# A change to a kernel

A Trainium2 kernel in raw Bass. Each change is traced through the code before it is run; then its result is given, and at the end why.

## The reference

~~~python
import numpy as np
import jax
import jax.numpy as jnp
def _softmax(x, axis=-1):
    return jax.nn.softmax(x, axis=axis)
def _gelu(x):
    return jax.nn.gelu(x, approximate=True)
def _silu(x):
    return jax.nn.silu(x)
def _sigmoid(x):
    return jax.nn.sigmoid(x)
def _layernorm(x, axis=-1, eps=1e-05):
    m = jnp.mean(x, axis=axis, keepdims=True)
    v = jnp.var(x, axis=axis, keepdims=True)
    return (x - m) / jnp.sqrt(v + eps)
def _scatter_add(tgt, idx, src, axis=0):
    return tgt.at[idx].add(src)
def _segment_sum(src, seg, n):
    return jax.ops.segment_sum(src, seg, n)
kernel_name = 'mk_cond_resid_d2_seqx_r4_c0d4d3'
def setup_inputs(seed: int=0):
    np.random.seed(seed)
    _w = jnp.asarray
    def _rec_inputs():
        import jax
        import jax.numpy as jnp
        _rk = jax.random.key(seed)
        x = -0.0003929 + 0.9999 * jax.random.normal(jax.random.fold_in(_rk, 1), (64, 64, 256), jnp.float32)
        _lenS = 64 - jax.random.randint(jax.random.fold_in(_rk, 7), (64,), 0, max(1, 64 // 4) + 1, jnp.int32)
        _lenS2 = 64 - jax.random.randint(jax.random.fold_in(_rk, 8), (64,), 0, max(1, 64 // 4) + 1, jnp.int32)
        cond_1024 = 0.00782532 + 1.00527 * jax.random.normal(jax.random.fold_in(_rk, 11), (64, 256), jnp.float32)
        return (x, cond_1024)
    x, cond_1024 = _rec_inputs()
    def _L0_cond_setup():
        import jax, jax.numpy as jnp
        import numpy as np
        EPS = 1e-08
        key = jax.random.key(seed)
        ks = jax.random.split(key, 8)
        B, S, D, H = (8, 512, 256, 256)
        scale = 1.0 / np.sqrt(D)
        return {'input_seq': jax.random.normal(ks[0], (B, S, D), dtype=jnp.float32), 'initial_hidden': jax.random.normal(ks[1], (B, H), dtype=jnp.float32), 'W_f': jax.random.normal(ks[2], (H, D), dtype=jnp.float32) * scale, 'b_f': jnp.zeros((H,), dtype=jnp.float32), 'W_i': jax.random.normal(ks[3], (H, D), dtype=jnp.float32) * scale, 'b_i': jnp.zeros((H,), dtype=jnp.float32), 'W_h': jax.random.normal(ks[4], (H, D), dtype=jnp.float32) * scale, 'b_h': jnp.zeros((H,), dtype=jnp.float32)}
    _L0_cond_all = _L0_cond_setup()
    _L0_cond_in = {k: v for k, v in _L0_cond_all.items() if k in ('W_f', 'b_f', 'W_i', 'b_i', 'W_h', 'b_h')}
    del _L0_cond_all
    def _L1_cond_setup():
        import jax, jax.numpy as jnp
        import numpy as np
        N, T, D, H = (128, 128, 256, 256)
        key = jax.random.key(seed)
        k1, k2, k3, k4 = jax.random.split(key, 4)
        x = jax.random.normal(k1, (N, T, D), dtype=jnp.float32)
        h0 = jax.random.normal(k2, (N, H), dtype=jnp.float32)
        Wx = jax.random.normal(k3, (D, H), dtype=jnp.float32) / np.sqrt(D)
        Wh = jax.random.normal(k4, (H, H), dtype=jnp.float32) / np.sqrt(H)
        b = jnp.zeros((H,), dtype=jnp.float32)
        return {'x': x, 'h0': h0, 'Wx': Wx, 'Wh': Wh, 'b': b}
    _L1_cond_all = _L1_cond_setup()
    _L1_cond_in = {k: v for k, v in _L1_cond_all.items() if k in ('Wx', 'Wh', 'b')}
    del _L1_cond_all
    return {'x': x, 'cond_1024': cond_1024, 'L0_cond_W_f': _L0_cond_in['W_f'], 'L0_cond_b_f': _L0_cond_in['b_f'], 'L0_cond_W_i': _L0_cond_in['W_i'], 'L0_cond_b_i': _L0_cond_in['b_i'], 'L0_cond_W_h': _L0_cond_in['W_h'], 'L0_cond_b_h': _L0_cond_in['b_h'], 'L1_cond_Wx': _L1_cond_in['Wx'], 'L1_cond_Wh': _L1_cond_in['Wh'], 'L1_cond_b': _L1_cond_in['b']}
def reference(x, cond_1024, L0_cond_W_f, L0_cond_b_f, L0_cond_W_i, L0_cond_b_i, L0_cond_W_h, L0_cond_b_h, L1_cond_Wx, L1_cond_Wh, L1_cond_b):
    import jax
    import jax.numpy as jnp
    def _L0_cond_ref(input_seq, initial_hidden, W_f, b_f, W_i, b_i, W_h, b_h):
        import jax, jax.numpy as jnp
        import numpy as np
        EPS = 1e-08
        forget_gate = jax.nn.sigmoid(jnp.einsum('bsd,hd->bsh', input_seq, W_f) + b_f)
        input_gate = jax.nn.sigmoid(jnp.einsum('bsd,hd->bsh', input_seq, W_i) + b_i)
        gate_sum = forget_gate + input_gate + EPS
        forget_norm = forget_gate / gate_sum
        input_norm = input_gate / gate_sum
        candidate = jnp.einsum('bsd,hd->bsh', input_seq, W_h) + b_h
        new_info = input_norm * candidate
        log_ret = jnp.log(forget_norm + EPS)
        log_cumprod = jnp.cumsum(log_ret, axis=1)
        B, _, H = log_cumprod.shape
        padded = jnp.concatenate([jnp.zeros((B, 1, H), dtype=log_cumprod.dtype), log_cumprod], axis=1)
        scaling = jnp.exp(log_cumprod[:, -1:, :] - padded[:, :-1, :])
        hidden = jnp.cumsum(scaling * new_info, axis=1)
        hidden = hidden + jnp.exp(log_cumprod) * initial_hidden[:, None, :]
        return hidden
    def _L1_cond_ref(x, h0, Wx, Wh, b):
        import jax, jax.numpy as jnp
        import numpy as np
        N, T, D, H = (128, 128, 256, 256)
        xp = jnp.einsum('ntd,dh->nth', x, Wx) + b
        def step(prev_h, xp_t):
            next_h = jnp.tanh(xp_t + prev_h @ Wh)
            return (next_h, next_h)
        _, h = jax.lax.scan(step, h0, jnp.swapaxes(xp, 0, 1))
        return jnp.swapaxes(h, 0, 1)
    x = x + _L0_cond_ref(x, cond_1024, L0_cond_W_f, L0_cond_b_f, L0_cond_W_i, L0_cond_b_i, L0_cond_W_h, L0_cond_b_h)
    x = x + _L1_cond_ref(x, cond_1024, L1_cond_Wx, L1_cond_Wh, L1_cond_b)
    return x
_drawn_inputs = setup_inputs
def setup_inputs(seed=0):
    import zlib
    import numpy as np
    out = dict(_drawn_inputs(seed))
    spreads = {'L0_cond_b_f': (0.0, 0.8),
     'L0_cond_b_i': (0.0, 0.8),
     'L0_cond_b_h': (0.0, 0.8),
     'L1_cond_b': (0.0, 0.1)}
    factors = {}
    for name, (base, spread) in spreads.items():
        noise = np.random.default_rng([zlib.crc32(name.encode()), seed]).standard_normal(out[name].shape)
        drawn = base * np.exp(spread * noise) if base else spread * noise
        out[name] = jnp.asarray(drawn.astype(out[name].dtype))
    for name, factor in factors.items():
        out[name] = (out[name] * factor).astype(out[name].dtype)
    return out
~~~

## The kernel

This version passes the check below.

~~~python
from contextlib import ExitStack
import concourse.bass as bass
from concourse import mybir
F32 = mybir.dt.float32
F32R = mybir.dt.float32r
BF16 = mybir.dt.bfloat16
ALU = mybir.AluOpType
ACT = mybir.ActivationFunctionType
P = 128
B = 64
S = 64
D = 256
HALVES = D // P
T = 8
NCH = S // T
COLS = T * B
CH = HALVES * COLS
RING = 4
EPS = 1e-8
def build(nc, x, cond, w_f, b_f, w_i, b_i, w_h, b_h, wx, wh, b_x, out):
    with ExitStack() as ctx:
        def sb(name, shape, dt=F32):
            return ctx.enter_context(nc.sbuf_tensor(name, shape, dt))
        def sem(name):
            return ctx.enter_context(nc.semaphore(name))
        x_rows = sb("x_rows", [P, 2, T // 2 * D])
        o_rows = x_rows
        d_first = x_rows[:, 0, :].rearrange("p (a c) -> p a c", a=2)
        x_hi = sb("x_hi", [P, NCH, HALVES, COLS], F32R)
        x_lo = sb("x_lo", [P, NCH, HALVES, COLS], F32R)
        r_d = sb("r_d", [P, NCH + 1, HALVES, COLS])
        q_s = sb("q_s", [P, NCH, HALVES, COLS])
        den = sb("den", [P, RING, HALVES, COLS])
        suf = sb("suf", [P, 2, HALVES, COLS])
        h_t = sb("h_t", [P, 2, HALVES, COLS])
        w_rows = h_t[:, :, :, :].rearrange("p n a c -> p (n a c)")[:, 0:3 * HALVES * D]\
            .rearrange("p (g a d) -> p g a d", g=3, a=HALVES)
        wt_hi = sb("wt_hi", [P, 3, HALVES, D], F32R)
        wt_lo = sb("wt_lo", [P, 3, HALVES, D], F32R)
        wx_f = sb("wx_f", [P, HALVES, D])
        wx_hi = sb("wx_hi", [P, HALVES, D], F32R)
        wx_lo = sb("wx_lo", [P, HALVES, D], F32R)
        wh_f = sb("wh_f", [P, HALVES, D])
        cond_rows = sb("cond_rows", [B, D])
        bias = sb("bias", [P, 3, HALVES])
        bx_rows = sb("bx_rows", [3, D])
        bx_rest = sb("bx_rest", [3, D])
        bx_part = sb("bx_part", [3, D], BF16)
        bx_part2 = sb("bx_part2", [3, D], BF16)
        bx_3 = sb("bx_3", [3, D], BF16)
        ones = sb("ones", [3, COLS], BF16)
        ident = sb("ident", [P, P])
        first = sb("first", [P, 1])
        ps = ctx.enter_context(nc.psum_tensor("ps", [P, 8, COLS], F32))
        XT, CAND = 4, 6
        x_landed = [sem(f"x_landed{q}") for q in range(2)]
        w_landed = [sem(f"w_landed{g}") for g in range(3)]
        cond_landed = sem("cond_landed")
        wx_landed = sem("wx_landed")
        wh_landed = sem("wh_landed")
        bias_landed = sem("bias_landed")
        bx_landed = sem("bx_landed")
        zeroed = sem("zeroed")
        ident_ready = sem("ident_ready")
        wt_in_psum = sem("wt_in_psum")
        wt_hi_ready = sem("wt_hi_ready")
        wt_lo_ready = sem("wt_lo_ready")
        h0_ready = sem("h0_ready")
        bx_step = sem("bx_step")
        bx_ready = sem("bx_ready")
        xt_in_psum = sem("xt_in_psum")
        x_hi_ready = sem("x_hi_ready")
        x_lo_ready = sem("x_lo_ready")
        gate_in_psum = sem("gate_in_psum")
        gate_ready = sem("gate_ready")
        den_ready = sem("den_ready")
        ln_ready = sem("ln_ready")
        inv_ready = sem("inv_ready")
        u_ready = sem("u_ready")
        r_ready = sem("r_ready")
        ones_ready = sem("ones_ready")
        suf_steps = sem("suf_steps")
        i_inv_ready = sem("i_inv_ready")
        q_ready = sem("q_ready")
        q_last_ready = sem("q_last_ready")
        cand_in_psum = sem("cand_in_psum")
        w_ready = [sem(f"w_ready{a}") for a in range(HALVES)]
        w_first_ready = sem("w_first_ready")
        w_second_ready = sem("w_second_ready")
        cand_moved = sem("cand_moved")
        w_moved_ready = sem("w_moved_ready")
        s_steps = sem("s_steps")
        d_steps = sem("d_steps")
        x_sum_ready = sem("x_sum_ready")
        xd_ready = sem("xd_ready")
        x1_ready = sem("x1_ready")
        x1_hi_ready = sem("x1_hi_ready")
        x1_lo_ready = sem("x1_lo_ready")
        z_in_psum = sem("z_in_psum")
        h_ready = sem("h_ready")
        o_ready = sem("o_ready")
        o_in_psum = sem("o_in_psum")
        o_rows_ready = sem("o_rows_ready")
        o_stored = [sem(f"o_stored{q}") for q in range(2)]
        def chunk_rows(tensor, c):
            return tensor[:, c * T:(c + 1) * T, :].rearrange("b (j k) d -> j b (k d)", j=2)
        def cols(t, n=1):
            return slice(t * B, (t + n) * B)
        def half_cols(th):
            return cols(th * T // 2, T // 2)
        def chunk_of(n):
            return NCH - 1 - n
        CAND_ORDER = [7, 6, 5, 0, 4, 3, 1, 2]
        CAND_BANK = [CAND, CAND, CAND, XT, 0, 2, CAND, 0]
        EARLY_AFTER = {2: 0, 4: 1, 6: 2}
        EARLY = len(EARLY_AFTER)
        MOVED = {4: x_rows[:, 1, :].rearrange("p (a c) -> p a c", a=2), 3: h_t[:, 1], 2: den[:, RING - 1]}
        MOVED_ORDER = list(MOVED)
        block = ctx.enter_context(nc.Block())
        @block.sync
        def _(sp):
            def load_x(n):
                for j in range(2):
                    sp.dma_start(x_rows[j * B:(j + 1) * B, n % 2, :], chunk_rows(x, chunk_of(n))[j])\
                        .then_inc(x_landed[n % 2], 16)
            load_x(0)
            for g, w in enumerate((w_f, w_i)):
                sp.dma_start(w_rows[:, g, :, :], w.rearrange("(a p) d -> p a d", p=P)).then_inc(w_landed[g], 16)
            load_x(1)
            sp.dma_start(w_rows[:, 2, :, :], w_h.rearrange("(a p) d -> p a d", p=P)).then_inc(w_landed[2], 16)
            sp.dma_start(cond_rows[:, :], cond).then_inc(cond_landed, 16)
            sp.dma_start(wx_f[:, :, :], wx.rearrange("(a p) d -> p a d", p=P)).then_inc(wx_landed, 16)
            sp.dma_start(wh_f[:, :, :], wh.rearrange("(a p) d -> p a d", p=P)).then_inc(wh_landed, 16)
            for n in range(2, NCH):
                sp.wait_ge(xt_in_psum, n - 1)
                load_x(n)
            for c in range(NCH):
                sp.wait_ge(o_rows_ready, 2 * c + 2)
                for j in range(2):
                    sp.dma_start(chunk_rows(out, c)[j], o_rows[j * B:(j + 1) * B, c % 2, :])\
                        .then_inc(o_stored[c % 2], 16)
            for q in range(2):
                sp.wait_ge(o_stored[q], 32 * (NCH // 2))
        @block.gpsimd
        def _(pool):
            nc.gpsimd.memset(ident[:, :], 0.0).then_inc(zeroed, 1)
            pool.wait_ge(zeroed, 1)
            nc.gpsimd.affine_select(out=ident[:, :], in_=ident[:, :], compare_op=ALU.not_equal, fill=1.0,
                                    base=0, pattern=[[-1, P]], channel_multiplier=1).then_inc(ident_ready, 1)
            def i_by_den(n):
                pool.wait_ge(inv_ready, n + 1)
                nc.gpsimd.tensor_tensor(q_s[:, chunk_of(n)], q_s[:, chunk_of(n)], den[:, n % RING], ALU.mult)\
                    .then_inc(i_inv_ready, 1)
            def q_chunk(n):
                pool.wait_ge(i_inv_ready, n + 1)
                pool.wait_ge(suf_steps, T * (n + 1))
                nc.gpsimd.tensor_tensor(q_s[:, chunk_of(n)], q_s[:, chunk_of(n)], suf[:, n % 2], ALU.mult)\
                    .then_inc(q_ready, 1)
            def x_sum(c):
                pool.wait_ge(x_lo_ready, NCH)
                if c >= RING:
                    pool.wait_ge(o_ready, 2 * (c - RING) + 2)
                else:
                    pool.wait_ge(i_inv_ready, NCH - RING + c + 1 if c < RING // 2 else NCH)
                    pool.wait_ge(u_ready, NCH - RING + c + 1)
                if c == RING - 1:
                    pool.wait_ge(w_moved_ready, MOVED_ORDER.index(2) + 1)
                nc.gpsimd.tensor_tensor(den[:, c % RING], x_hi[:, c].bitcast(F32), x_lo[:, c].bitcast(F32),
                                        ALU.add).then_inc(x_sum_ready, 1)
            def d_of(c):
                return d_first if c == 0 else r_d[:, c + 1]
            def d_half(c, th):
                for t in range(th * T // 2, (th + 1) * T // 2):
                    if c or t:
                        pool.wait_ge(d_steps, T * c + t)
                    before = d_of(c)[:, :, cols(t - 1)] if t else d_of(c - 1)[:, :, cols(T - 1)]
                    nc.gpsimd.tensor_tensor(d_of(c)[:, :, cols(t)], d_of(c)[:, :, cols(t)], before, ALU.mult)\
                        .then_inc(d_steps, 1)
                pool.wait_ge(x_sum_ready, c + 1)
                pool.wait_ge(d_steps, T * c + (th + 1) * T // 2)
                nc.gpsimd.tensor_tensor(den[:, c % RING, :, half_cols(th)], den[:, c % RING, :, half_cols(th)],
                                        d_of(c)[:, :, half_cols(th)], ALU.add).then_inc(xd_ready, 1)
            def plus_eps(n):
                c = chunk_of(n)
                pool.wait_ge(u_ready, n + 1)
                if c:
                    pool.wait_ge(suf_steps, T * (n + 1))
                nc.gpsimd.tensor_scalar(d_of(c), r_d[:, c + 1], 1.0, EPS, ALU.mult, ALU.add).then_inc(r_ready, 1)
            i_by_den(0)
            for n in range(NCH - 3):
                i_by_den(n + 1)
                q_chunk(n)
                plus_eps(n)
            x_sum(0)
            x_sum(1)
            pool.wait_ge(xt_in_psum, NCH)
            i_by_den(NCH - 1)
            plus_eps(NCH - 1)
            pool.wait_ge(r_ready, NCH - 2)
            pool.wait_ge(h0_ready, 2)
            d_half(0, 0)
            i_by_den(NCH - 2)
            d_half(0, 1)
            plus_eps(NCH - 2)
            pool.wait_ge(r_ready, NCH - 1)
            d_half(1, 0)
            d_half(1, 1)
            q_chunk(NCH - 3)
            plus_eps(NCH - 3)
            pool.wait_ge(r_ready, NCH)
            for c in range(2, NCH):
                x_sum(c)
                d_half(c, 0)
                d_half(c, 1)
        @block.scalar
        def _(act):
            act.wait_ge(ones_ready, 1)
            nc.scalar.activation(first[:, :], first[:, :], ACT.Sigmoid)
            with nc.allow_non_contiguous_dma(reason="three bias vectors of 1 KB"):
                for g, b in enumerate((b_f, b_i, b_h)):
                    act.dma_start(bias[:, g, :], b.rearrange("(a p) -> p a", p=P)).then_inc(bias_landed, 16)
            for j in range(3):
                act.dma_start(bx_rows[j:j + 1, :], b_x.rearrange("(a n) -> a n", a=1)).then_inc(bx_landed, 16)
            def split_x(n):
                act.wait_ge(xt_in_psum, n + 1)
                nc.scalar.activation(x_hi[:, chunk_of(n)], ps[:, XT:XT + 2], ACT.Copy).then_inc(x_hi_ready, 1)
            def split_w(g):
                act.wait_ge(wt_in_psum, g + 1)
                nc.scalar.activation(wt_hi[:, g], ps[:, g].rearrange("p (a h) -> p a h", a=HALVES), ACT.Copy)\
                    .then_inc(wt_hi_ready, 1)
            def sigmoids(n):
                c = chunk_of(n)
                for g in range(2):
                    for a in range(HALVES):
                        act.wait_ge(gate_in_psum, 4 * n + 2 * g + a + 1)
                        to = (r_d[:, c + 1, a], q_s[:, c, a])[g]
                        nc.scalar.activation(to, ps[:, 2 * g + a], ACT.Sigmoid, bias=bias[:, g, a:a + 1])\
                            .then_inc(gate_ready, 1)
            def inverses(n):
                for k in range(n, n + 2):
                    act.wait_ge(den_ready, k + 1)
                    nc.scalar.activation(den[:, k % RING], den[:, k % RING], ACT.Ln).then_inc(ln_ready, 1)
                    if k == n and n + 3 < NCH:
                        split_x(n + 3)
                for k in range(n, n + 2):
                    act.wait_ge(ln_ready, k + 1)
                    nc.scalar.activation(den[:, k % RING], den[:, k % RING], ACT.Exp, scale=-1.0)\
                        .then_inc(inv_ready, 1)
            split_w(0)
            split_x(0)
            split_w(1)
            split_w(2)
            act.wait_ge(wt_in_psum, 4)
            for a in range(HALVES):
                nc.scalar.activation(r_d[:, 0, a, cols(T - 1)], ps[:, 3, cols(a)], ACT.Copy).then_inc(h0_ready, 1)
            act.wait_ge(wx_landed, 16)
            nc.scalar.activation(wx_hi[:, :, :], wx_f[:, :, :], ACT.Copy).then_inc(wt_hi_ready, 1)
            act.wait_ge(bias_landed, 48)
            split_x(1)
            for n in range(0, NCH, 2):
                sigmoids(n)
                if n + 2 < NCH:
                    split_x(n + 2)
                sigmoids(n + 1)
                inverses(n)
            def tanh(c, t):
                if c >= 2 and t == 0:
                    act.wait_ge(o_ready, 2 * (c - 1))
                if c == 1 and t == 0:
                    act.wait_ge(w_moved_ready, MOVED_ORDER.index(3) + 1)
                for a in range(HALVES):
                    act.wait_ge(z_in_psum, HALVES * (T * c + t) + a + 1)
                    nc.scalar.activation(h_t[:, c % 2, a, cols(t)],
                                         ps[:, 4 * (c % 2) + 2 * a + t % 2, cols(t // 2)], ACT.Tanh)\
                        .then_inc(h_ready, 1)
            def split_x1(c, th):
                act.wait_ge(x1_ready, 2 * c + th + 1)
                nc.scalar.activation(x_hi[:, c, :, half_cols(th)], den[:, c % RING, :, half_cols(th)], ACT.Copy)\
                    .then_inc(x1_hi_ready, 1)
            def out_rows(c, part):
                act.wait_ge(o_in_psum, T // 2 * c + 2 * part + 2)
                if c == 1 and part == 0:
                    act.wait_ge(w_moved_ready, MOVED_ORDER.index(4) + 1)
                if c >= 2 and part == 0:
                    act.wait_ge(o_stored[c % 2], 32 * (c // 2))
                banks = slice(4 * (c % 2) + 2 * part, 4 * (c % 2) + 2 * part + 2)
                to = o_rows[:, c % 2, 2 * part * D:2 * (part + 1) * D].rearrange("p (k d) -> p k d", k=2)
                nc.scalar.activation(to, ps[:, banks, D:2 * D], ACT.Copy).then_inc(o_rows_ready, 1)
            def move_candidate(c):
                for a in range(HALVES):
                    m = CAND_ORDER.index(c)
                    act.wait_ge(cand_in_psum, 2 * m + a + 1)
                    nc.scalar.activation(MOVED[c][:, a], ps[:, CAND_BANK[m] + a], ACT.Identity,
                                         bias=bias[:, 2, a:a + 1]).then_inc(cand_moved, 1)
            act.wait_ge(xt_in_psum, NCH)
            move_candidate(4)
            move_candidate(3)
            act.wait_ge(i_inv_ready, NCH - 1)
            act.wait_ge(u_ready, NCH)
            move_candidate(2)
            split_x1(0, 0)
            split_x1(0, 1)
            for c in range(NCH):
                for t in range(T):
                    tanh(c, t)
                    if c + 1 < NCH and t in ((0, 1) if c else (2, 3)):
                        split_x1(c + 1, t % 2)
                    if c and t in (2, 3):
                        out_rows(c - 1, t - 2)
            out_rows(NCH - 1, 0)
            out_rows(NCH - 1, 1)
        @block.vector
        def _(dve):
            def chunk_split(n):
                dve.wait_ge(x_hi_ready, n + 1)
                c = chunk_of(n)
                nc.vector.tensor_tensor(x_lo[:, c], ps[:, XT:XT + 2], x_hi[:, c].bitcast(F32), ALU.subtract)\
                    .then_inc(x_lo_ready, 1)
            def weight_split(g):
                dve.wait_ge(wt_hi_ready, g + 1)
                nc.vector.tensor_tensor(wt_lo[:, g], ps[:, g].rearrange("p (a h) -> p a h", a=HALVES),
                                        wt_hi[:, g].bitcast(F32), ALU.subtract).then_inc(wt_lo_ready, 1)
            def denominator(n):
                c = chunk_of(n)
                dve.wait_ge(gate_ready, 4 * n + 4)
                if n >= RING:
                    dve.wait_ge(i_inv_ready, n - RING + 1)
                nc.vector.scalar_tensor_tensor(den[:, n % RING], r_d[:, c + 1], EPS, q_s[:, c], ALU.add, ALU.add)\
                    .then_inc(den_ready, 1)
            def ratio(n):
                c = chunk_of(n)
                dve.wait_ge(inv_ready, n + 1)
                nc.vector.tensor_tensor(r_d[:, c + 1], r_d[:, c + 1], den[:, n % RING], ALU.mult).then_inc(u_ready, 1)
                dve.wait_ge(u_ready, n + 1)
            def suffix(n, t):
                c = chunk_of(n)
                k = T - 1 - t
                if n >= 2 and k == 0:
                    dve.wait_ge(q_ready, n - 1)
                if n or k:
                    dve.wait_ge(suf_steps, T * n + k)
                after = suf[:, n % 2, :, cols(t + 1)] if t < T - 1 else suf[:, (n + 1) % 2, :, cols(0)]
                nc.vector.scalar_tensor_tensor(suf[:, n % 2, :, cols(t)], r_d[:, c + 1, :, cols(t)], EPS, after,
                                               ALU.add, ALU.mult).then_inc(suf_steps, 1)
            def weighted(m, a):
                dve.wait_ge(cand_in_psum, 2 * m + a + 1)
                c = CAND_ORDER[m]
                if c >= 2:
                    dve.wait_ge(q_ready, NCH - c)
                else:
                    dve.wait_ge(q_last_ready, 3)
                ready = w_ready[a] if c >= 2 else w_second_ready
                nc.vector.scalar_tensor_tensor(q_s[:, c, a], ps[:, CAND_BANK[m] + a], bias[:, 2, a:a + 1], q_s[:, c, a],
                                               ALU.add, ALU.mult).then_inc(ready, 1)
            def weighted_first(th):
                dve.wait_ge(q_last_ready, 1 + th)
                for a in range(HALVES):
                    dve.wait_ge(cand_in_psum, 2 * CAND_ORDER.index(0) + a + 1)
                    nc.vector.scalar_tensor_tensor(q_s[:, 0, a, half_cols(th)],
                                                   ps[:, CAND_BANK[CAND_ORDER.index(0)] + a, half_cols(th)],
                                                   bias[:, 2, a:a + 1], q_s[:, 0, a, half_cols(th)],
                                                   ALU.add, ALU.mult).then_inc(w_first_ready, 1)
            def q_last(c, th=None):
                at = half_cols(th) if th is not None else slice(0, COLS)
                dve.wait_ge(i_inv_ready, NCH - 1 + c)
                dve.wait_ge(suf_steps, T * NCH)
                nc.vector.tensor_tensor(q_s[:, c, :, at], q_s[:, c, :, at], suf[:, chunk_of(c) % 2, :, at], ALU.mult)\
                    .then_inc(q_last_ready, 1)
            def prefix(c, t):
                if c == 0 and t == 0:
                    return
                if c or t > 1:
                    dve.wait_ge(s_steps, T * c + t - 1)
                before = q_s[:, c, :, cols(t - 1)] if t else q_s[:, c - 1, :, cols(T - 1)]
                now = q_s[:, c, :, cols(t)]
                nc.vector.tensor_tensor(now, now, before, ALU.add).then_inc(s_steps, 1)
            def first_layer(c, th):
                dve.wait_ge(s_steps, T * c + (th + 1) * T // 2 - 1)
                dve.wait_ge(xd_ready, 2 * c + th + 1)
                nc.vector.tensor_tensor(den[:, c % RING, :, half_cols(th)], den[:, c % RING, :, half_cols(th)],
                                        q_s[:, c, :, half_cols(th)], ALU.add).then_inc(x1_ready, 1)
            def x1_rest(c, th):
                dve.wait_ge(x1_hi_ready, 2 * c + th + 1)
                nc.vector.tensor_tensor(x_lo[:, c, :, half_cols(th)], den[:, c % RING, :, half_cols(th)],
                                        x_hi[:, c, :, half_cols(th)].bitcast(F32), ALU.subtract)\
                    .then_inc(x1_lo_ready, 1)
            def out_sum(c, th):
                dve.wait_ge(h_ready, HALVES * (T * c + (th + 1) * T // 2))
                if c >= 2 and th == 0:
                    dve.wait_ge(o_in_psum, T // 2 * (c - 1))
                to = suf[:, c % 2].rearrange("p a (k j b) -> p j a k b", j=2, k=T // 2)[:, th]
                x1 = den[:, c % RING, :, half_cols(th)].rearrange("p a (k b) -> p a k b", b=B)
                h = h_t[:, c % 2, :, half_cols(th)].rearrange("p a (k b) -> p a k b", b=B)
                nc.vector.tensor_tensor(to, x1, h, ALU.add).then_inc(o_ready, 1)
            nc.vector.memset(first[:, :], 0.0).then_inc(ones_ready, 1)
            nc.vector.memset(ones[:, :], 1.0).then_inc(ones_ready, 1)
            nc.vector.memset(suf[:, 1, :, cols(0)], 1.0).then_inc(ones_ready, 1)
            weight_split(0)
            chunk_split(0)
            weight_split(1)
            weight_split(2)
            dve.wait_ge(wt_hi_ready, 4)
            nc.vector.tensor_tensor(wx_lo[:, :, :], wx_f[:, :, :], wx_hi[:, :, :].bitcast(F32), ALU.subtract)\
                .then_inc(wt_lo_ready, 1)
            steps = [0]
            def bx(ins):
                steps[0] += 1
                ins.then_inc(bx_step, 1)
                dve.wait_ge(bx_step, steps[0])
            dve.wait_ge(bx_landed, 48)
            dve.wait_ge(ident_ready, 1)
            bx(nc.vector.tensor_copy(bx_part[:, :], bx_rows[:, :]))
            bx(nc.vector.tensor_scalar(bx_3[:, :], bx_part[:, :], ident[0:3, 0:1], None, ALU.mult))
            rest = bx_rows
            for j in (1, 2):
                bx(nc.vector.tensor_tensor(bx_rest[:, :], rest[:, :], bx_part[:, :], ALU.subtract))
                bx(nc.vector.tensor_copy(bx_part[:, :], bx_rest[:, :]))
                bx(nc.vector.tensor_scalar(bx_part2[:, :], bx_part[:, :], ident[0:3, j:j + 1], None, ALU.mult))
                bx(nc.vector.tensor_tensor(bx_3[:, :], bx_3[:, :], bx_part2[:, :], ALU.add))
                rest = bx_rest
            nc.vector.tensor_copy(bx_part[:, :], bx_3[:, :]).then_inc(bx_ready, 1)
            dve.wait_ge(ones_ready, 3)
            def product(m):
                for a in range(HALVES):
                    weighted(m, a)
            def suffixes(n):
                for t in range(T - 1, -1, -1):
                    suffix(n, t)
            chunk_split(1)
            for n in range(0, NCH, 2):
                if n:
                    ratio(n - 2)
                denominator(n)
                if n:
                    suffixes(n - 2)
                if n + 2 < NCH:
                    chunk_split(n + 2)
                denominator(n + 1)
                if n + 3 < NCH:
                    chunk_split(n + 3)
                if n:
                    ratio(n - 1)
                    suffixes(n - 1)
                    product(n // 2 - 1)
            ratio(NCH - 2)
            ratio(NCH - 1)
            suffixes(NCH - 2)
            suffixes(NCH - 1)
            for th in range(2):
                q_last(0, th)
                weighted_first(th)
                for t in range(th * T // 2, (th + 1) * T // 2):
                    if t == 1 or t == T // 2:
                        dve.wait_ge(w_first_ready, 2 * th + 2)
                    prefix(0, t)
                first_layer(0, th)
                x1_rest(0, th)
            q_last(1)
            product(CAND_ORDER.index(1))
            dve.wait_ge(w_second_ready, 2)
            for t in range(T):
                prefix(1, t)
            for th in range(2):
                first_layer(1, th)
            for th in range(2):
                x1_rest(1, th)
            for n, c in enumerate(MOVED_ORDER):
                dve.wait_ge(cand_moved, 2 * n + 2)
                dve.wait_ge(q_ready, NCH - c)
                nc.vector.tensor_tensor(q_s[:, c], q_s[:, c], MOVED[c], ALU.mult).then_inc(w_moved_ready, 1)
            dve.wait_ge(w_moved_ready, 3)
            for c in range(NCH):
                if c:
                    out_sum(c - 1, 1)
                if c and c + 1 < NCH:
                    for th in range(2):
                        x1_rest(c + 1, th)
                if c + 2 < NCH:
                    for t in range(T):
                        prefix(c + 2, t)
                    for th in range(2):
                        first_layer(c + 2, th)
                out_sum(c, 0)
            out_sum(NCH - 1, 1)
        @block.tensor
        def _(pe):
            def transpose_w(g):
                pe.wait_ge(w_landed[g], 16)
                for dk in range(HALVES):
                    for a in range(HALVES):
                        last = nc.tensor.transpose(ps[:, g, dk * D + a * P:dk * D + (a + 1) * P],
                                                   w_rows[:, g, a, dk * P:(dk + 1) * P], ident[:, :])
                last.then_inc(wt_in_psum, 1)
            def transpose_x(n):
                pe.wait_ge(x_landed[n % 2], 32 * (n // 2 + 1))
                if n:
                    pe.wait_ge(x_lo_ready, n)
                for k in range(T // 2):
                    for dk in range(HALVES):
                        to = ps[:, XT + dk].rearrange("p (j k b) -> p k j b", j=2, k=T // 2)[:, k]
                        last = nc.tensor.transpose(to, x_rows[:, n % 2, k * D + dk * P:k * D + (dk + 1) * P],
                                                   ident[:, :])
                last.then_inc(xt_in_psum, 1)
            def split_products(to, w_hi, w_lo, c, dk, a, at, start=False, stop=False):
                rows = slice(a * P, (a + 1) * P)
                for n, (w, v) in enumerate(((w_lo, x_hi), (w_hi, x_lo), (w_hi, x_hi))):
                    last = nc.tensor.matmul(to, w[:, dk, rows], at(v[:, c, dk]), start=start and n == 0,
                                            stop=stop and n == 2, skip_group_check=True)
                return last
            def all_cols(v):
                return v
            def gates(n):
                pe.wait_ge(x_hi_ready, n + 1)
                pe.wait_ge(x_lo_ready, n + 1)
                for g in range(2):
                    if n == 0:
                        pe.wait_ge(wt_lo_ready, g + 1)
                    for a in range(HALVES):
                        if n:
                            pe.wait_ge(gate_ready, 4 * (n - 1) + 2 * g + a + 1)
                        for dk in range(HALVES):
                            last = split_products(ps[:, 2 * g + a], wt_hi[:, g], wt_lo[:, g], chunk_of(n), dk, a,
                                                  all_cols, dk == 0, dk == 1)
                        last.then_inc(gate_in_psum, 1)
            def candidate(m):
                if m > EARLY:
                    pe.wait_ge(gate_ready, 4 * NCH)
                before = max((k for k in range(m) if CAND_BANK[k] == CAND_BANK[m]), default=None)
                for a in range(HALVES):
                    if before is not None:
                        if CAND_ORDER[before] in MOVED:
                            pe.wait_ge(cand_moved, 2 * MOVED_ORDER.index(CAND_ORDER[before]) + a + 1)
                        else:
                            pe.wait_ge(w_ready[a], before + 1)
                    for dk in range(HALVES):
                        last = split_products(ps[:, CAND_BANK[m] + a], wt_hi[:, 2], wt_lo[:, 2], CAND_ORDER[m], dk, a,
                                              all_cols, dk == 0, dk == 1)
                    last.then_inc(cand_in_psum, 1)
            pe.wait_ge(ident_ready, 1)
            transpose_w(0)
            transpose_x(0)
            transpose_w(1)
            transpose_w(2)
            pe.wait_ge(cond_landed, 16)
            for a in range(HALVES):
                last = nc.tensor.transpose(ps[:, 3, cols(a)], cond_rows[:, a * P:(a + 1) * P], ident[0:B, 0:B])
            last.then_inc(wt_in_psum, 1)
            pe.wait_ge(wt_lo_ready, 3)
            pe.wait_ge(h0_ready, 2)
            for n in range(NCH):
                if n + 1 < NCH:
                    transpose_x(n + 1)
                gates(n)
                if n in EARLY_AFTER:
                    candidate(EARLY_AFTER[n])
            for m in range(EARLY, NCH):
                candidate(m)
            def project(c, bank, part, steps=slice(0, T // 2), first=True):
                a, par = bank // 2, bank % 2
                n = (steps.stop - steps.start) * B
                to = ps[:, 4 * (c % 2) + bank, steps.start * B:steps.stop * B]
                if part == 0:
                    nc.tensor.matmul(to, bx_part[:, a * P:(a + 1) * P], ones[:, 0:n], start=first, stop=False,
                                     skip_group_check=True)
                def at(v):
                    return v.rearrange("p (s r b) -> p r s b", r=2, b=B)[:, par, steps]
                split_products(to, wx_hi, wx_lo, c, part, a, at)
            def step_part(c, t, dk, a):
                if c or t:
                    before = h_t[:, (c - (t == 0)) % 2, dk, cols((t - 1) % T)]
                else:
                    before = r_d[:, 0, dk, cols(T - 1)]
                return nc.tensor.matmul(ps[:, 4 * (c % 2) + 2 * a + t % 2, cols(t // 2)],
                                        wh_f[:, dk, a * P:(a + 1) * P], before, start=False, stop=dk == 1,
                                        skip_group_check=True)
            def transpose_out(c, k):
                if k == 0:
                    pe.wait_ge(o_ready, 2 * c + 2)
                for a in range(HALVES):
                    last = nc.tensor.transpose(ps[:, 4 * (c % 2) + k, D + a * P:D + (a + 1) * P],
                                               suf[:, c % 2, a, k * P:(k + 1) * P], ident[:, :])
                last.then_inc(o_in_psum, 1)
            def between(c, slot):
                if c and slot in (3, 4, 5, 6):
                    transpose_out(c - 1, slot - 3)
                if c + 1 == NCH:
                    return
                if c == 0 and slot in (1, 3, 5, 7):
                    pe.wait_ge(x1_lo_ready, 2)
                    for part in range(2):
                        project(0, (1, 0, 3, 2)[slot // 2], part, slice(T // 4, T // 2), False)
                if c == 0:
                    parts = ((slot - 9,) if slot < 15 else (6, 7)) if slot >= 9 else ()
                else:
                    parts = (slot - 7,) if 7 <= slot < 15 else ()
                for p in parts:
                    if p == 0:
                        pe.wait_ge(x1_lo_ready, 2 * (c + 1) + 2)
                    if p == 0 and c == 0:
                        pe.wait_ge(w_first_ready, 4)
                        pe.wait_ge(w_second_ready, 2)
                    if c and p in (0, 4):
                        pe.wait_ge(o_rows_ready, 2 * (c - 1) + 1 + p // 4)
                    project(c + 1, p // 2, p % 2)
            pe.wait_ge(cand_moved, 2 * len(MOVED))
            pe.wait_ge(wt_lo_ready, 4)
            pe.wait_ge(bx_ready, 1)
            pe.wait_ge(wh_landed, 16)
            pe.wait_ge(x1_lo_ready, 1)
            for bank in range(4):
                for part in range(2):
                    project(0, bank, part, slice(0, T // 4), True)
            for c in range(NCH):
                for t in range(T):
                    if c or t:
                        pe.wait_ge(h_ready, HALVES * (T * c + t) - 1)
                    step_part(c, t, 0, 0)
                    between(c, 2 * t)
                    if c or t:
                        pe.wait_ge(h_ready, HALVES * (T * c + t))
                    step_part(c, t, 1, 0).then_inc(z_in_psum, 1)
                    step_part(c, t, 0, 1)
                    step_part(c, t, 1, 1).then_inc(z_in_psum, 1)
                    between(c, 2 * t + 1)
            for k in range(T // 2):
                transpose_out(NCH - 1, k)
_INS = ['x', 'cond_1024', 'L0_cond_W_f', 'L0_cond_b_f', 'L0_cond_W_i', 'L0_cond_b_i', 'L0_cond_W_h', 'L0_cond_b_h',
        'L1_cond_Wx', 'L1_cond_Wh', 'L1_cond_b']
def kernel(**inputs):
    import numpy as np
    import concourse.bacc as bacc
    from concourse.bass_utils import run_bass_kernel_spmd
    nc = bacc.Bacc("TRN2", target_bir_lowering=False, num_devices=1)
    arrays, args = {}, []
    for name in _INS:
        a = np.ascontiguousarray(inputs[name])
        arrays[f"in_{name}"] = a
        args.append(nc.dram_tensor(f"in_{name}", a.shape, mybir.dt.from_np(a.dtype), kind="ExternalInput").ap())
    out = nc.dram_tensor("out_x", (B, S, D), F32, kind="ExternalOutput").ap()
    build(nc, *args, out)
    result = run_bass_kernel_spmd(nc, [arrays], core_ids=[0])
    return result.results[0]["out_x"]
~~~

## The check

Each version is built for the chip and then run in the instruction-level simulator with its race detector on. The run must end, and the outputs must be finite and agree with the reference within bounds. A version can fail by a data race, a semaphore race, a deadlock, NaN or inf, wrong values, a read of memory that it has not written, or a refusal by the build. The simulator fills memory that was never written with NaN and refuses most reads of bytes that still belong to an earlier tile. The race detector takes semaphore waits and drains, with what follows from them, as order. Queue order serves between TensorE's matmuls and transposes, except in the row-tile case below; on another engine it does not order a compute instruction's write after an earlier compute instruction's read, whatever the distance. It also counts as data races, when nothing orders them, two engines on one PSUM bank and 32-partition quadrant, reads included; two matmuls from different row tiles of one tiling mode into one bank and quadrant; and two Pool instructions in which different Q7 cores both read or both write the same 16 partitions, the cores being counted from each operand's start partition. A wait on an engine's compute instruction covers its earlier compute instructions. Most reads of SBUF or PSUM bytes last written under another tensor's name are refused, padding included.

## Change 1, to the kernel above

~~~diff
--- before.py
+++ after.py
@@ -16,6 +16,7 @@
 COLS = T * B
 CH = HALVES * COLS
 RING = 4
+SUF = 3
 EPS = 1e-8
 def build(nc, x, cond, w_f, b_f, w_i, b_i, w_h, b_h, wx, wh, b_x, out):
     with ExitStack() as ctx:
@@ -31,7 +32,7 @@
         r_d = sb("r_d", [P, NCH + 1, HALVES, COLS])
         q_s = sb("q_s", [P, NCH, HALVES, COLS])
         den = sb("den", [P, RING, HALVES, COLS])
-        suf = sb("suf", [P, 2, HALVES, COLS])
+        suf = sb("suf", [P, SUF, HALVES, COLS])
         h_t = sb("h_t", [P, 2, HALVES, COLS])
         w_rows = h_t[:, :, :, :].rearrange("p n a c -> p (n a c)")[:, 0:3 * HALVES * D]\
             .rearrange("p (g a d) -> p g a d", g=3, a=HALVES)
@@ -154,7 +155,7 @@
             def q_chunk(n):
                 pool.wait_ge(i_inv_ready, n + 1)
                 pool.wait_ge(suf_steps, T * (n + 1))
-                nc.gpsimd.tensor_tensor(q_s[:, chunk_of(n)], q_s[:, chunk_of(n)], suf[:, n % 2], ALU.mult)\
+                nc.gpsimd.tensor_tensor(q_s[:, chunk_of(n)], q_s[:, chunk_of(n)], suf[:, n % SUF], ALU.mult)\
                     .then_inc(q_ready, 1)
             def x_sum(c):
                 pool.wait_ge(x_lo_ready, NCH)
@@ -335,12 +336,12 @@
             def suffix(n, t):
                 c = chunk_of(n)
                 k = T - 1 - t
-                if n >= 2 and k == 0:
-                    dve.wait_ge(q_ready, n - 1)
+                if n >= SUF and k == 0:
+                    dve.wait_ge(q_ready, n - SUF + 1)
                 if n or k:
                     dve.wait_ge(suf_steps, T * n + k)
-                after = suf[:, n % 2, :, cols(t + 1)] if t < T - 1 else suf[:, (n + 1) % 2, :, cols(0)]
-                nc.vector.scalar_tensor_tensor(suf[:, n % 2, :, cols(t)], r_d[:, c + 1, :, cols(t)], EPS, after,
+                after = suf[:, n % SUF, :, cols(t + 1)] if t < T - 1 else suf[:, (n - 1) % SUF, :, cols(0)]
+                nc.vector.scalar_tensor_tensor(suf[:, n % SUF, :, cols(t)], r_d[:, c + 1, :, cols(t)], EPS, after,
                                                ALU.add, ALU.mult).then_inc(suf_steps, 1)
             def weighted(m, a):
                 dve.wait_ge(cand_in_psum, 2 * m + a + 1)
@@ -364,7 +365,7 @@
                 at = half_cols(th) if th is not None else slice(0, COLS)
                 dve.wait_ge(i_inv_ready, NCH - 1 + c)
                 dve.wait_ge(suf_steps, T * NCH)
-                nc.vector.tensor_tensor(q_s[:, c, :, at], q_s[:, c, :, at], suf[:, chunk_of(c) % 2, :, at], ALU.mult)\
+                nc.vector.tensor_tensor(q_s[:, c, :, at], q_s[:, c, :, at], suf[:, chunk_of(c) % SUF, :, at], ALU.mult)\
                     .then_inc(q_last_ready, 1)
             def prefix(c, t):
                 if c == 0 and t == 0:
@@ -394,7 +395,7 @@
                 nc.vector.tensor_tensor(to, x1, h, ALU.add).then_inc(o_ready, 1)
             nc.vector.memset(first[:, :], 0.0).then_inc(ones_ready, 1)
             nc.vector.memset(ones[:, :], 1.0).then_inc(ones_ready, 1)
-            nc.vector.memset(suf[:, 1, :, cols(0)], 1.0).then_inc(ones_ready, 1)
+            nc.vector.memset(suf[:, SUF - 1, :, cols(0)], 1.0).then_inc(ones_ready, 1)
             weight_split(0)
             chunk_split(0)
             weight_split(1)
@@ -433,6 +434,8 @@
                 denominator(n)
                 if n:
                     suffixes(n - 2)
+                if n >= 4:
+                    product(n // 2 - 1)
                 if n + 2 < NCH:
                     chunk_split(n + 2)
                 denominator(n + 1)
@@ -441,7 +444,8 @@
                 if n:
                     ratio(n - 1)
                     suffixes(n - 1)
-                    product(n // 2 - 1)
+                if n == 2:
+                    product(0)
             ratio(NCH - 2)
             ratio(NCH - 1)
             suffixes(NCH - 2)
~~~

### Trace

1. Hunks in order.
   - A constant `SUF = 3` is added.
   - `suf` goes from two slots to three.
   - `q_chunk` on Pool reads `suf[:, n % SUF]`.
   - `suffix` writes slot `n % SUF`, takes `after` from `(n - 1) % SUF`, and waits for `q_ready >= n - SUF + 1` once `n >= SUF`.
   - `q_last` reads slot `chunk_of(c) % SUF`.
   - The 1.0 seed goes to slot `SUF - 1`.
   - `product(n // 2 - 1)` for n = 4 and 6 moves up, to between `suffixes(n - 2)` and `chunk_split(n + 2)`; at n = 2 `product(0)` stays at the end.
   - Unchanged: `out_sum` and `transpose_out`, on `suf[:, c % 2]`.

2. Space, in bytes per partition.
   - x_rows 8192, x_hi and x_lo 65536, r_d 36864, q_s 32768, den 16384: 159744.
   - suf 12288 and h_t 8192: 180224.
   - wt_hi and wt_lo 12288, four wx/wh tensors 8192: 200704.
   - cond_rows 1024, bias 24, bx_rows and bx_rest 2048, three bf16 bx tensors 1536, ones 1024, ident 512, first 4: 206876.
   - The Trainium skill's SBUF page leaves about 208 KiB = 212992 once the descriptor scratch is taken. It fits with about 5,900 to spare, more than rounding of the small tensors can use.

3. The recurrence by hand.
   - n = 0, t = 7: `after` is slot (-1) % 3 = 2, cols(0), the very place the memset fills; `dve.wait_ge(ones_ready, 3)` orders it.
   - n = 1 writes slot 1 and starts from slot 0; n = 2 writes slot 2 from slot 1; n = 3 writes slot 0 from slot 2; n = 7 writes slot 1 from slot 0.
   - Each start is cols(0) of n - 1, its last step, and `suf_steps >= T * n` covers it. The old `(n + 1) % 2` equals `(n - 1) % 2`, so the meaning is kept.
   - At n = 2, t = 0 the seed is overwritten; its reader was step 1 of `suf_steps`, long since awaited.

4. Does a suffix overwrite a slot that Pool still reads? `suffix(n)` reuses the slot of n - 3, read by `q_chunk(n - 3)`. Pool issues `q_chunk` in ascending n, so that read is increment n - 2 of `q_ready`. The wait gives n - 3 + 1 = n - 2: n = 3 waits 1, n = 5 waits 3, n = 7 waits 5. Below n = 3 no Pool read of the slot exists. Exact.

5. What went with the longer wait? Before, `suffix(7)` needed `q_ready >= 6`, that is `q_chunk(5)`, which Pool runs only after `d_half(1, 1)`. Now 5 suffices, and `q_chunk(5)` may run after all suffixes. It reads slot 5 % 3 = 2. After n = 5 no suffix takes slot 2 (6 takes 0, 7 takes 1), and `out_sum` uses only slots 0 and 1. Nothing overwrites it.

6. Users of the old transitive order, on VectorE after the suffixes.
   - `q_last(0)` waits `i_inv_ready >= 7`; Pool's seventh `i_by_den` is n = 7, chunk 0. `q_last(1)` waits 8, which is n = 6, chunk 1.
   - `first_layer` waits `xd_ready`, which covers the Pool sum into `den`.
   - `x1_rest(0)` overwrites `x_lo[0]`: Pool's `x_sum(0)` precedes `xd_ready`, and the candidate matmuls on it are covered by `cand_in_psum` in `weighted_first`.
   - The moved products wait `q_ready >= NCH - c`: 4, 5, 6. The 6 is for c = 2, whose factor is `q_chunk(5)`, so that dependency has its own wait.
   - Pool's `plus_eps(6)` changes `r_d[:, 2]` in place only after `suf_steps >= 56`, when `suffix(6)` is done; `plus_eps(7)` writes `d_first`, leaving `r_d[:, 1]` for `suffix(7)`.

7. Do `q_last` and `out_sum` agree with the slots? `q_last(0)`: 7 % 3 = 1. `q_last(1)`: 6 % 3 = 0. Those hold n = 7 and n = 6. `out_sum(0)` later writes slot 0 and `out_sum(1)` slot 1. The readers there are `q_last` (`q_last_ready >= 3` in `product` of chunk 1), the suffix steps (`suf_steps >= 64`), and `q_chunk(3)` and `q_chunk(4)` (waits 4 and 5). ScalarE's `out_rows(0)` overwrites `d_first`, which `d_half(1, 0)` reads; it comes by `o_in_psum` from `out_sum(0)`, behind `first_layer(1)` with `xd_ready >= 3`. Ordered.

8. Can the earlier `product(1)` at n = 4 lock up the queues? It needs `cand_in_psum >= 3` and 4, and `q_ready >= 2`.
   - `candidate(1)` follows `gates(4)` on TensorE. `denominator(4)`, just ahead on VectorE, has already waited `gate_ready >= 20`, so `gates(4)` ran. `candidate(1)` then wants only `w_ready[a] >= 1`, from `product(0)` at n = 2.
   - `q_chunk(1)` stands behind `i_by_den(2)`, needing `inv_ready >= 3`, which `ratio(2)` has already awaited, and `plus_eps(0)`; it needs `suf_steps >= 16`, done at n = 2.
   - No link requires `chunk_split(6)` or `denominator(5)`, which now come later.

9. `product(2)` at n = 6: `denominator(6)` has awaited `gate_ready >= 28`, so `gates(6)` and the `transpose_x(7)` ahead of it ran (`x_lo_ready >= 7` came from `chunk_split(6)` at n = 4). `candidate(2)` needs `w_ready[a] >= 2`, from `product(1)`. `q_chunk(2)` needs `i_by_den(3)` (`inv_ready >= 4`) and `suf_steps >= 24`, given by `suffixes(2)` at n = 4. No cycle. `product(0)` at n = 2 keeps its place, and `w_ready` still reaches 3 for `candidate(6)`.

10. PSUM and `q_s` around the moved product: `weighted` reads banks 6 and 7, `cand_in_psum` awaited per bank, and the next candidate there waits `w_ready[a]`. The neighbouring `chunk_split` uses banks 4 and 5. `q_s[:, 6]` and `q_s[:, 5]` reach their prefix sums behind `dve.wait_ge(w_moved_ready, 3)`, which covers earlier VectorE work. Each semaphore touched still has one incrementing engine.

11. Weighing. The riskiest new access is the late `q_chunk(5)` read of slot 2 after the loosened `suffix(7)` wait; the slot is not rewritten, and its product's consumer has `dve.wait_ge(q_ready, NCH - c)` = 6. The moved products wait only on work that needs no later VectorE instruction. No fault is found, so a pass is forecast.

Verdict before the run: it passes the check (chance of passing: 95 in 100).

### Result

The version passed the check.

## Why change 1 passed

A near version gave wrong values:

~~~text
output 0 (64, 64, 256): relative error 1.546e-01 (under 2e-2 is asked for); farthest at (50, 49, 191): -3.8677453994750977 for -1.2293753623962402
~~~

From that version to this one:

~~~diff
--- before.py
+++ after.py
@@ -341,5 +341,5 @@
                 if n or k:
                     dve.wait_ge(suf_steps, T * n + k)
-                after = suf[:, n % 2, :, cols(t + 1)] if t < T - 1 else suf[:, (n - 1) % SUF, :, cols(0)]
+                after = suf[:, n % SUF, :, cols(t + 1)] if t < T - 1 else suf[:, (n - 1) % SUF, :, cols(0)]
                 nc.vector.scalar_tensor_tensor(suf[:, n % SUF, :, cols(t)], r_d[:, c + 1, :, cols(t)], EPS, after,
                                                ALU.add, ALU.mult).then_inc(suf_steps, 1)
~~~

Moving `suf` from two slots to three is safe only if every index of the suffix ring moves together (`out_sum` and `transpose_out` reuse the buffer later and keep `c % 2`), and the chain inside a chunk could most easily have broken. `suffix` writes `suf[:, n % SUF, :, cols(t)]`, and the line that keeps the chain right is `after = suf[:, n % SUF, :, cols(t + 1)] if t < T - 1 else suf[:, (n - 1) % SUF, :, cols(0)]`.

The near version differs there alone, reading `n % 2`. For n = 0, 1, 6 and 7 both moduli name the same slot. For n = 2 to 5 it reads slots 0, 1, 0, 1 while the writes go to 2, 0, 1, 2, so steps t = 6 down to 0 multiply by the suffix of chunk n = 0, 1, 3 and 4. Those bytes are written and ordered, so the values stay finite and the message is wrong values. n = 6 and 7 inherit the error through `cols(0)` of n = 5. The farthest point, step 49, lies in chunk 6 (n = 1), whose own suffix is right; the running sum in `prefix` likely carried the error there.

Reuse is covered by `dve.wait_ge(q_ready, n - SUF + 1)`. The deciding rule comes from the code: one modulus for the suffix writer and all readers of the suffixes.

On a chip. No chip run of this version is shown, and a pass in the simulator leaves that open.

The trace in hindsight. The forecast was right. Step 3 decided it, running the recurrence through seed, chunk start and last trip; step 4 closed slot reuse (waits 1, 3, 5 at n = 3, 5, 7). Recounted: 206876 bytes with about 5,900 left of about 208 KiB, `q_last` slots 1 and 0, and the moved products' `q_ready` waits 4, 5, 6. The result settles the doubts over the late `q_chunk(5)` read and over the earlier products in steps 8 and 9. Step 3 covered the reads inside a chunk only implicitly; it spelled out just the starts from the slot before. No step rested on left-out lines.

To carry over. When a ring of slots grows, check that the write, both neighbour reads, the seed, the consumers and the reuse wait all use the new count, and test a trip where old and new moduli differ (here n = 2 to 5), since the first two and last two trips agree.
